# Reordering work across the engines at three hand-offs: end of cross-attention with context pooling, the per-batch projection pipeline, and the first-layer weight split of the expert tiles

A Trainium2 kernel in raw Bass, reviewed for correctness before it was run.

## The reference

~~~python
import numpy as np
import jax
import jax.numpy as jnp
def _softmax(x, axis=-1):
    return jax.nn.softmax(x, axis=axis)
def _gelu(x):
    return jax.nn.gelu(x, approximate=True)
def _silu(x):
    return jax.nn.silu(x)
def _sigmoid(x):
    return jax.nn.sigmoid(x)
def _layernorm(x, axis=-1, eps=1e-05):
    m = jnp.mean(x, axis=axis, keepdims=True)
    v = jnp.var(x, axis=axis, keepdims=True)
    return (x - m) / jnp.sqrt(v + eps)
def _scatter_add(tgt, idx, src, axis=0):
    return tgt.at[idx].add(src)
def _segment_sum(src, seg, n):
    return jax.ops.segment_sum(src, seg, n)
kernel_name = 'mk_flamingo_gated_d1_seqx_r2_1efce2'
def setup_inputs(seed: int=0):
    np.random.seed(seed)
    _w = jnp.asarray
    def _rec_inputs():
        import jax
        import jax.numpy as jnp
        _rk = jax.random.key(seed)
        x = 7.22e-05 + 1 * jax.random.normal(jax.random.fold_in(_rk, 1), (16, 100, 512), jnp.float32)
        _lenS = 100 - jax.random.randint(jax.random.fold_in(_rk, 7), (16,), 0, max(1, 100 // 4) + 1, jnp.int32)
        _lenS2 = 722 - jax.random.randint(jax.random.fold_in(_rk, 8), (16,), 0, max(1, 722 // 4) + 1, jnp.int32)
        _ctx_1024P = jax.random.normal(jax.random.fold_in(_rk, 11), (16, 16, 512), jnp.float32)
        _ctx_1024c = jax.random.dirichlet(jax.random.fold_in(_rk, 511), 0.3 * jnp.ones((16,), jnp.float32), (16, 722))
        _ctx_1024t = jnp.einsum('bsk,bkd->bsd', _ctx_1024c, _ctx_1024P)
        _ctx_1024t = _ctx_1024t * jax.lax.rsqrt(jnp.mean(jnp.square(_ctx_1024t)) + 1e-12) * 0.953939
        ctx_1024 = -0.000514642 + 1.00011 * (_ctx_1024t + 0.3 * jax.random.normal(jax.random.fold_in(_rk, 611), (16, 722, 512), jnp.float32))
        _g = jax.random.normal(jax.random.fold_in(_rk, 9001), (2, 1), jnp.float32)
        _g = jnp.sign(_g) * jnp.maximum(jnp.abs(_g), 1.0) + (_g == 0) * 1.0
        g_xattn = _g[0]
        g_ffn = _g[1]
        return (x, ctx_1024, g_xattn, g_ffn)
    x, ctx_1024, g_xattn, g_ffn = _rec_inputs()
    def _L0_xattn_setup():
        import jax, jax.numpy as jnp
        import numpy as np
        B, L_ENC, L_DEC, D = (16, 256, 128, 512)
        key = jax.random.key(seed)
        k1, k2, k3, k4, k5, k6 = jax.random.split(key, 6)
        encoder_hc = jax.random.normal(k1, (B, L_ENC, D), dtype=jnp.float32)
        decoder_hq = jax.random.normal(k2, (B, L_DEC, D), dtype=jnp.float32)
        w_sim = jax.random.normal(k3, (3 * D,), dtype=jnp.float32) * 0.02
        b_sim = jax.random.normal(k4, (1,), dtype=jnp.float32) * 0.02
        W_qv = jax.random.normal(k5, (4 * D, D), dtype=jnp.float32) * 0.02
        b_qv = jax.random.normal(k6, (D,), dtype=jnp.float32) * 0.02
        return {'encoder_hc': encoder_hc, 'decoder_hq': decoder_hq, 'w_sim': w_sim, 'b_sim': b_sim, 'W_qv': W_qv, 'b_qv': b_qv}
    _L0_xattn_all = _L0_xattn_setup()
    _L0_xattn_in = {k: v for k, v in _L0_xattn_all.items() if k in ('w_sim', 'b_sim', 'W_qv', 'b_qv')}
    del _L0_xattn_all
    def _L0_ffn_setup():
        import jax, jax.numpy as jnp
        import numpy as np
        import math
        D = 512
        H = 16
        E = 8
        TOPK = 2
        LAT = D // 2
        KPH = LAT // H
        HD = D // H
        def _forward(hs, q_w, q_b, k_w, k_b, v_w, v_b, o_w, o_b, router_w, router_b, w1, b1, w2, b2):
            B, S, _ = hs.shape
            Q = (hs @ q_w + q_b).reshape(B, S, H, HD).transpose(0, 2, 1, 3)
            K = (hs @ k_w + k_b).reshape(B, S, H, KPH).transpose(0, 2, 1, 3)
            V = (hs @ v_w + v_b).reshape(B, S, H, KPH).transpose(0, 2, 1, 3)
            scores = jnp.einsum('bhsk,bhtk->bhst', Q[..., :KPH], K) / math.sqrt(KPH)
            attn = jax.nn.softmax(scores, axis=-1)
            ao = jnp.einsum('bhst,bhtv->bhsv', attn, V)
            ao = ao.transpose(0, 2, 1, 3).reshape(B, S, H * KPH)
            ao = jnp.concatenate([ao, jnp.zeros((B, S, D - LAT), ao.dtype)], axis=-1)
            mla_out = ao @ o_w + o_b
            probs = jax.nn.softmax(mla_out @ router_w + router_b, axis=-1)
            topw, topi = jax.lax.top_k(probs, TOPK)
            topw = topw / (topw.sum(-1, keepdims=True) + 1e-08)
            combine = jnp.sum(jax.nn.one_hot(topi, E, dtype=probs.dtype) * topw[..., None], axis=-2)
            h1 = jnp.einsum('bsd,edf->ebsf', mla_out, w1) + b1[:, None, None, :]
            h1 = jax.nn.gelu(h1, approximate=False)
            h2 = jnp.einsum('ebsf,efd->ebsd', h1, w2) + b2[:, None, None, :]
            moe_out = jnp.einsum('bse,ebsd->bsd', combine, h2)
            return hs + 0.3 * moe_out
        key = jax.random.key(seed)
        ks = jax.random.split(key, 16)
        s = 0.02
        inp = {'hidden_states': jax.random.normal(ks[0], (2, 1024, D), jnp.float32), 'q_w': jax.random.normal(ks[1], (D, D), jnp.float32) * s, 'q_b': jnp.zeros((D,), jnp.float32), 'k_w': jax.random.normal(ks[2], (D, LAT), jnp.float32) * s, 'k_b': jnp.zeros((LAT,), jnp.float32), 'v_w': jax.random.normal(ks[3], (D, LAT), jnp.float32) * s, 'v_b': jnp.zeros((LAT,), jnp.float32), 'o_w': jax.random.normal(ks[4], (D, D), jnp.float32) * s, 'o_b': jnp.zeros((D,), jnp.float32), 'router_w': jax.random.normal(ks[5], (D, E), jnp.float32) * s, 'router_b': jnp.zeros((E,), jnp.float32), 'w1': jax.random.normal(ks[6], (E, D, 2 * D), jnp.float32) * s, 'b1': jnp.zeros((E, 2 * D), jnp.float32), 'w2': jax.random.normal(ks[7], (E, 2 * D, D), jnp.float32) * s, 'b2': jnp.zeros((E, D), jnp.float32)}
        return inp
    _L0_ffn_all = _L0_ffn_setup()
    _L0_ffn_in = {k: v for k, v in _L0_ffn_all.items() if k in ('q_w', 'q_b', 'k_w', 'k_b', 'v_w', 'v_b', 'o_w', 'o_b', 'router_w', 'router_b', 'w1', 'b1', 'w2', 'b2')}
    del _L0_ffn_all
    return {'x': x, 'ctx_1024': ctx_1024, 'g_xattn': g_xattn, 'g_ffn': g_ffn, 'L0_xattn_w_sim': _L0_xattn_in['w_sim'], 'L0_xattn_b_sim': _L0_xattn_in['b_sim'], 'L0_xattn_W_qv': _L0_xattn_in['W_qv'], 'L0_xattn_b_qv': _L0_xattn_in['b_qv'], 'L0_ffn_q_w': _L0_ffn_in['q_w'], 'L0_ffn_q_b': _L0_ffn_in['q_b'], 'L0_ffn_k_w': _L0_ffn_in['k_w'], 'L0_ffn_k_b': _L0_ffn_in['k_b'], 'L0_ffn_v_w': _L0_ffn_in['v_w'], 'L0_ffn_v_b': _L0_ffn_in['v_b'], 'L0_ffn_o_w': _L0_ffn_in['o_w'], 'L0_ffn_o_b': _L0_ffn_in['o_b'], 'L0_ffn_router_w': _L0_ffn_in['router_w'], 'L0_ffn_router_b': _L0_ffn_in['router_b'], 'L0_ffn_w1': _L0_ffn_in['w1'], 'L0_ffn_b1': _L0_ffn_in['b1'], 'L0_ffn_w2': _L0_ffn_in['w2'], 'L0_ffn_b2': _L0_ffn_in['b2']}
def reference(x, ctx_1024, g_xattn, g_ffn, L0_xattn_w_sim, L0_xattn_b_sim, L0_xattn_W_qv, L0_xattn_b_qv, L0_ffn_q_w, L0_ffn_q_b, L0_ffn_k_w, L0_ffn_k_b, L0_ffn_v_w, L0_ffn_v_b, L0_ffn_o_w, L0_ffn_o_b, L0_ffn_router_w, L0_ffn_router_b, L0_ffn_w1, L0_ffn_b1, L0_ffn_w2, L0_ffn_b2):
    import jax
    import jax.numpy as jnp
    def _L0_xattn_ref(encoder_hc, decoder_hq, w_sim, b_sim, W_qv, b_qv):
        import jax, jax.numpy as jnp
        import numpy as np
        B, L_ENC, L_DEC, D = (16, 256, 128, 512)
        d = encoder_hc.shape[-1]
        w1, w2, w3 = (w_sim[:d], w_sim[d:2 * d], w_sim[2 * d:])
        Sim = (encoder_hc @ w1)[:, :, None] + (decoder_hq @ w2)[:, None, :] + jnp.einsum('bid,bjd->bij', encoder_hc * w3, decoder_hq) + b_sim[0]
        A = jax.nn.softmax(Sim, axis=2)
        hq_hat = jnp.einsum('bij,bjd->bid', A, decoder_hq)
        Batt = jax.nn.softmax(jnp.max(Sim, axis=2), axis=1)
        hc_bar = jnp.einsum('bi,bid->bd', Batt, encoder_hc)[:, None, :]
        hc_hat = jnp.broadcast_to(hc_bar, encoder_hc.shape)
        feats = jnp.concatenate([encoder_hc, hq_hat, encoder_hc * hq_hat, encoder_hc * hc_hat], axis=-1)
        hcq = feats @ W_qv + b_qv
        return hcq
    def _L0_ffn_ref(hidden_states, q_w, q_b, k_w, k_b, v_w, v_b, o_w, o_b, router_w, router_b, w1, b1, w2, b2):
        import jax, jax.numpy as jnp
        import numpy as np
        import math
        D = 512
        H = 16
        E = 8
        TOPK = 2
        LAT = D // 2
        KPH = LAT // H
        HD = D // H
        def _forward(hs, q_w, q_b, k_w, k_b, v_w, v_b, o_w, o_b, router_w, router_b, w1, b1, w2, b2):
            B, S, _ = hs.shape
            Q = (hs @ q_w + q_b).reshape(B, S, H, HD).transpose(0, 2, 1, 3)
            K = (hs @ k_w + k_b).reshape(B, S, H, KPH).transpose(0, 2, 1, 3)
            V = (hs @ v_w + v_b).reshape(B, S, H, KPH).transpose(0, 2, 1, 3)
            scores = jnp.einsum('bhsk,bhtk->bhst', Q[..., :KPH], K) / math.sqrt(KPH)
            attn = jax.nn.softmax(scores, axis=-1)
            ao = jnp.einsum('bhst,bhtv->bhsv', attn, V)
            ao = ao.transpose(0, 2, 1, 3).reshape(B, S, H * KPH)
            ao = jnp.concatenate([ao, jnp.zeros((B, S, D - LAT), ao.dtype)], axis=-1)
            mla_out = ao @ o_w + o_b
            probs = jax.nn.softmax(mla_out @ router_w + router_b, axis=-1)
            topw, topi = jax.lax.top_k(probs, TOPK)
            topw = topw / (topw.sum(-1, keepdims=True) + 1e-08)
            combine = jnp.sum(jax.nn.one_hot(topi, E, dtype=probs.dtype) * topw[..., None], axis=-2)
            h1 = jnp.einsum('bsd,edf->ebsf', mla_out, w1) + b1[:, None, None, :]
            h1 = jax.nn.gelu(h1, approximate=False)
            h2 = jnp.einsum('ebsf,efd->ebsd', h1, w2) + b2[:, None, None, :]
            moe_out = jnp.einsum('bse,ebsd->bsd', combine, h2)
            return hs + 0.3 * moe_out
        return _forward(hidden_states, q_w, q_b, k_w, k_b, v_w, v_b, o_w, o_b, router_w, router_b, w1, b1, w2, b2)
    x = x + jnp.tanh(g_xattn[0]) * _L0_xattn_ref(_layernorm(x, axis=-1), ctx_1024, L0_xattn_w_sim, L0_xattn_b_sim, L0_xattn_W_qv, L0_xattn_b_qv)
    x = x + jnp.tanh(g_ffn[0]) * _L0_ffn_ref(_layernorm(x, axis=-1), L0_ffn_q_w, L0_ffn_q_b, L0_ffn_k_w, L0_ffn_k_b, L0_ffn_v_w, L0_ffn_v_b, L0_ffn_o_w, L0_ffn_o_b, L0_ffn_router_w, L0_ffn_router_b, L0_ffn_w1, L0_ffn_b1, L0_ffn_w2, L0_ffn_b2)
    return x
_drawn_inputs = setup_inputs
def setup_inputs(seed=0):
    import zlib
    import numpy as np
    out = dict(_drawn_inputs(seed))
    spreads = {'L0_ffn_q_b': (0.0, 0.8),
     'L0_ffn_k_b': (0.0, 0.8),
     'L0_ffn_v_b': (0.0, 0.1),
     'L0_ffn_o_b': (0.0, 0.1),
     'L0_ffn_router_b': (0.0, 0.1),
     'L0_ffn_b1': (0.0, 0.1),
     'L0_ffn_b2': (0.0, 0.1)}
    factors = {'L0_xattn_b_qv': 3.996, 'L0_ffn_q_w': 8.0, 'L0_ffn_k_w': 8.0, 'L0_ffn_w1': 2.874}
    for name, (base, spread) in spreads.items():
        noise = np.random.default_rng([zlib.crc32(name.encode()), seed]).standard_normal(out[name].shape)
        drawn = base * np.exp(spread * noise) if base else spread * noise
        out[name] = jnp.asarray(drawn.astype(out[name].dtype))
    for name, factor in factors.items():
        out[name] = (out[name] * factor).astype(out[name].dtype)
    return out
~~~

## The kernel before

This version passed the check below.

Parts that the change does not touch are left out, as marked.

~~~python
from collections import namedtuple
from contextlib import ExitStack
import numpy as np
import concourse.bass as bass
from concourse import mybir
F32 = mybir.dt.float32
F32R = mybir.dt.float32r
U32 = mybir.dt.uint32
ALU = mybir.AluOpType
ACT = mybir.ActivationFunctionType
AX = mybir.AxisListType
P = 128
B, S, D = 16, 100, 512
C = 722
KC = D // P
JC = -(-C // P)
JREST = C - (JC - 1) * P
NF = 3 * KC
NS = 2 * KC
H, KPH = 16, 16
LAT = H * KPH
HB = P // KPH
NB = LAT // P
HD = D // H
E, FF = 8, 2 * D
FC = FF // P
EPS = 1e-5
TOP = 2
TR = 256
TW = TR // P
NT = (TOP * B * S + E * (TR - 1)) // TR
NTE = -(-B * S // TR)
NG = 8
LIST = B * S + TR + 64
CLEARS = 12
CLEAR_ROWS = E * LIST // P // CLEARS
Stages = namedtuple("Stages", "cur prev route place ahead")
def chunk_rows(j):
    return P if j < JC - 1 else JREST
def apart(eng, done):
    eng.wait_ge(done, 1)
def over_batches(eng, step):
    step(0, 0)
    step(1, 1)
    with eng.Fori(1, B // 2 - 1) as i:
        step(2 * i, 0)
        step(2 * i + 1, 1)
    step(B - 2, 0)
    step(B - 1, 1)
def over_tiles(eng, step):
    with eng.Fori(0, NT // 2 - 1) as i:
        step(2 * i, 0, True)
        step(2 * i + 1, 1, True)
    step(NT - 2, 0, True)
    step(NT - 1, 1, False)
def over_attend_steps(eng, step):
# ... lines 57 to 65 left out
def build(nc, x, ctx_1024, g_xattn, g_ffn, w_sim, b_sim, W_qv, b_qv, q_w, q_b, k_w, k_b, v_w, v_b, o_w, o_b,
          router_w, router_b, w1, b1, w2, b2, out):
    stack = ExitStack()
    with stack:
        base = -(-nc.sbuf_base // 32) * 32
        cursor = [base]
        def place(name, shape, dt=F32):
            size = int(np.prod(shape[1:])) * 4
            t = nc.alloc_sbuf_tensor_at(name, shape, dt, offset=cursor[0])
            cursor[0] += -(-size // 32) * 32
            return t
        def sem(name):
            return stack.enter_context(nc.semaphore(name))
        ident = place("ident", [P, P])
        ones = place("ones", [P, P])
        head_mask = place("head_mask", [P, HB])
        iota_e = place("iota_e", [P, E])
# ... lines 83 to 94 left out
        rowsim_all = place("rowsim_all", [S, B])
        rmax = place("rmax", [S, B])
        pool_max = place("pool_max", [B, 1])
        pool_maxb = place("pool_maxb", [B, S])
        pool_e = place("pool_e", [S, B])
        pool_w = place("pool_w", [S, B])
        psum_row = place("psum_row", [S, 1])
# ... lines 102 to 161 left out
        V = [place(f"V{i}", [S, H, KPH + 1]) for i in range(2)]
# ... lines 163 to 218 left out
        lists = nc.dram_tensor("lists", [E * LIST, D], F32).ap()
        tile_out = nc.dram_tensor("tile_out", [NT * TR, D], F32).ap()
        b1_rows = nc.dram_tensor("b1_rows", [E, P, FC], F32).ap()
        bank = [stack.enter_context(nc.psum_tensor(f"bank{i}", [P, 512], F32)) for i in range(6)]
        pair = stack.enter_context(nc.psum_tensor("pair", [P, 2, 512], F32))
# ... lines 224 to 259 left out
        hq_ps = sem("hq_ps")
        hq_sb = sem("hq_sb")
        pool_a = sem("pool_a")
        pool_b = sem("pool_b")
        pool_c = sem("pool_c")
        pool_exp = sem("pool_exp")
        pool_d = sem("pool_d")
        pool_ps = sem("pool_ps")
        diag_done = sem("diag_done")
        eb_done = sem("eb_done")
# ... lines 270 to 344 left out
        mTl_done = sem("mTl_done")
        w1h_done = sem("w1h_done")
        w1l_done = sem("w1l_done")
        w2h_done = sem("w2h_done")
        w2l_done = sem("w2l_done")
# ... lines 350 to 363 left out
        N_CONSTS = 3 + E + H
        N_CROSS = 6
        NPOOL = 17
        N_ATTW = 3 * KC + 1
        @block.sync
        def _(sp):
            with nc.allow_non_contiguous_dma(reason="short vectors laid over partitions"):
# ... lines 371 to 385 left out
                def load_ctx(b, p):
                    full = (JC - 1) * P
                    even = JREST - JREST % 16
                    for half, done in enumerate((hq_half, hq_ps)):
                        cols = slice(half * D // 2, (half + 1) * D // 2)
                        if not (isinstance(b, int) and b < 2):
                            sp.wait_ge(done, b - 1)
                        sp.dma_start(ctx[p][:, 0:JC - 1, cols],
# ... lines 394 to 467 left out
                def tile(t, p, more):
                    if more:
                        e = tile_expert(t + 1)
                        sp.wait_ge(xT_ps, TW * (t + 1))
                        load_rows(t + 1)
                        sp.wait_ge(w1l_done, (t + 1) * FC)
                        load_w1(e)
                        sp.wait_ge(y_sb, TW * t + 2)
# ... lines 476 to 488 left out
        def _(pool):
            n = 0
            def own(ins):
# ... lines 492 to 494 left out
                pool.wait_ge(pool_const, n)
            own(pool.memset(ident[:, :], 0.0))
            own(pool.affine_select(out=ident[:, :], in_=ident[:, :], compare_op=ALU.not_equal, fill=1.0, base=0,
                                   pattern=[[-1, P]], channel_multiplier=1))
            own(pool.memset(ones[:, :], 1.0))
            own(pool.memset(minus_half[:, :], -0.5))
            own(pool.memset(head_mask[:, :], 1.0))
# ... lines 502 to 505 left out
            own(pool.iota(iota_e[:, :], pattern=[[1, E]], base=0, channel_multiplier=0,
                          allow_small_or_imprecise_dtypes=True))
            own(pool.memset(before[:, :], 1.0))
            own(pool.affine_select(out=before[:, :], in_=before[:, :], compare_op=ALU.is_gt, fill=0.0, base=0,
# ... lines 510 to 513 left out
            for dst, count, step in ((tile_row, NTE, TR), (list_row, E, LIST), (tile_no, NT, 1)):
                own(pool.iota(dst[:, :], pattern=[[step, count]], base=0, channel_multiplier=0,
                              allow_small_or_imprecise_dtypes=True))
            own(pool.memset(run[:, :], 0.0))
            own(pool.memset(zeros[:, :], 0.0))
# ... lines 519 to 558 left out
        def _(act):
            act.wait_ge(cross_consts_loaded, N_CROSS * 16)
            act.preload_act_table(ACT.Exp)
            act.activation(tg[:, :], g_b[:, :], ACT.Tanh).then_inc(gate_done, 1)
            def evac_ctxT(nb, chunks):
# ... lines 564 to 570 left out
            def cross(b, p):
                last = isinstance(b, int) and b == B - 1
                apart(act, pool_const)
                act.wait_ge(max_done, b + 1)
                act.wait_ge(probT_ps, 2 * b)
                act.activation(prob[:, :].rearrange("s (u n) -> s u n", u=2), pair[0:S, :, 0:C // 2], ACT.Exp,
                               bias=nmax_all[:, bass.ds(b, 1)],
                               accum_out=psum_row[:, :]).then_inc(exp_done, 1)
                if not last:
                    evac_ctxT(b + 1, (0, 2))
                for u in range(2):
                    act.wait_ge(probT_ps, 2 * b + u + 1)
                    act.wait_ge(hq_ps, b)
                    act.activation(probT[:, 3 * u:3 * u + 2, :],
                                   pair[:, u, 0:2 * S].rearrange("p (c s) -> p c s", c=2), ACT.Copy)
                    r = chunk_rows(3 * u + 2)
                    act.activation(probT[0:r, 3 * u + 2, :], pair[0:r, u, 2 * S:3 * S], ACT.Copy) \
                        .then_inc(probT_sb, 1)
                if not last:
                    evac_ctxT(b + 1, (4,))
                apart(act, pool_const)
                act.wait_ge(hq_ps, b + 1)
                act.activation(fT[:, b, KC:2 * KC, :], bank[5][:, 0:KC * S].rearrange("p (c s) -> p c s", c=KC),
                               ACT.Copy).then_inc(hq_sb, 1)
            over_batches(act, cross)
            act.wait_ge(pool_c, 1)
            act.activation(pool_e[:, :], pool_e[:, :], ACT.Exp).then_inc(pool_exp, 1)
            def round_first(nb, q):
                if not (isinstance(nb, int) and nb < 2):
                    act.wait_ge(y_done, nb - 1)
                apart(act, pool_const)
                act.wait_ge(hq_sb, nb + 1)
                act.activation(fh[q][:, 0:2 * KC, :], fT[:, nb, :, :], ACT.Copy).then_inc(fh_lowhalf, 1)
            def scale_w(nb, q):
                act.wait_ge(hcb_done, nb + 1)
                if not (isinstance(nb, int) and nb == 0):
                    act.wait_ge(Wel_done, KC * nb)
                for c in range(KC):
                    act.activation(We[:, c, :], W_bar[:, c, :], ACT.Copy, scale=hcb[q][:, c:c + 1]) \
                        .then_inc(W_scaled, 1)
            def round_second(nb, q):
                act.wait_ge(prod_done, nb + 1)
                act.activation(fh[q][:, 2 * KC:NF, :], prod[:, :, :], ACT.Copy).then_inc(fh_highhalf, 1)
            act.wait_ge(pool_d, 1)
# ... lines 615 to 618 left out
            def project(b, p):
                if not (isinstance(b, int) and b == 0):
                    act.wait_ge(y_done, b)
                for c in range(KC):
                    act.wait_ge(We_done, KC * b + c + 1)
                    act.activation(Weh[:, c, :], We[:, c, :], ACT.Copy).then_inc(Weh_done, 1)
                if not (isinstance(b, int) and b == B - 1):
                    round_first(b + 1, 1 - p)
                    scale_w(b + 1, 1 - p)
# ... lines 628 to 634 left out
            def exponentials(t, u):
                act.wait_ge(sub_done, 2 * t + u + 1)
                act.activation(att[u][:, :, :], att[u][:, :, :], ACT.Exp, scale=float(KPH) ** -0.5) \
                    .then_inc(att_exp, 1)
            def hsT_to_sbuf(b):
# ... lines 640 to 643 left out
            def attend(t, p, do):
# ... lines 645 to 650 left out
                if do.route:
                    act.wait_ge(neg_top_done, t - 1)
                    act.activation(rp[:, :], logit[:, :], ACT.Exp, bias=neg_top[:, :], accum_out=esum[:, :]) \
                        .then_inc(router_exp, 1)
                if do.prev:
                    attT_to_sbuf(t - 1, 1)
                if do.cur:
                    exponentials(t, 0)
                if do.prev:
                    act.wait_ge(aoT_ps, t)
                    act.activation(aoT[:, :, :], aoT_bank.rearrange("p (g s) -> p g s", g=NB), ACT.Copy) \
                        .then_inc(aoT_sb, 1)
                if do.ahead:
                    hsT_to_sbuf(t + 1)
                if do.cur:
                    exponentials(t, 1)
            over_attend_steps(act, attend)
            act.sem_inc(gelu_done, 2)
            act.preload_act_table(ACT.Gelu)
            for i in range(2):
                act.wait_ge(scattered[i], TOP * (B // 2) * 16)
            def high_w1(t):
                act.wait_ge(raw1_loaded, (t + 1) * 16)
                act.wait_ge(h_ps, t * FC + 1)
                for i in range(FC):
                    act.activation(w1h[:, i // 2, (i % 2) * D:(i % 2 + 1) * D], raw1[:, i, :], ACT.Copy) \
                        .then_inc(w1h_done, 1)
            def high_rows(t, p):
                act.wait_ge(xT_ps, TW * (t + 1))
                for w in range(TW):
                    act.activation(mTh[p][:, :, w * P:(w + 1) * P], bank[2 + w][:, :].rearrange("p (c n) -> p c n", c=KC),
                                   ACT.Copy).then_inc(mTh_done, 1)
            high_w1(0)
            high_rows(0, 0)
            def tile(t, p, more):
                act.wait_ge(bias_loaded[p], (t - p) * 16 + 32)
                act.wait_ge(raw2_loaded, (t + 1) * 16)
                act.wait_ge(o_ps, TW * t + 1)
                for f in range(FC):
                    act.activation(w2h[:, f, :], raw2[:, f, :], ACT.Copy).then_inc(w2h_done, 1)
                    act.wait_ge(h_ps, t * FC + f + 2)
                    act.wait_ge(h1l_done, t * FC + f + 1)
                    act.activation(h1f[f % 2][:, :], bank[f % 2][:, 0:TR], ACT.Gelu, bias=b1_t[p][:, f:f + 1]) \
                        .then_inc(gelu_done, 1)
                if more:
                    high_rows(t + 1, 1 - p)
                    high_w1(t + 1)
            over_tiles(act, tile)
        @block.tensor
        def _(pe):
            pe.wait_ge(pool_const, NPOOL)
            def hc_transposes(nb):
                pe.wait_ge(hc_ready, nb + 1)
                pe.wait_ge(aT_ready, nb)
                for c in range(KC):
                    t = nc.tensor.transpose(bank[0][:, c * S:(c + 1) * S], hc[:, c * P:(c + 1) * P], ident[0:S, 0:S])
                t.then_inc(hcT_ps, 1)
            def ctx_transposes(nb, p, chunks):
                pe.wait_ge(ctx_loaded[p], (nb - p) * 48 + 96)
                for j in chunks:
                    r = chunk_rows(j)
                    pe.wait_ge(ctxT_odd if j % 2 else ctxT_even, nb * (JC // 2) + j // 4)
                    for c in range(KC):
                        t = nc.tensor.transpose(bank[1 + j % 4][:, c * P:c * P + r], ctx[p][0:r, j, c * P:(c + 1) * P],
                                                ident[0:r, 0:r])
                    t.then_inc(ctxT_ps, 1)
            ctx_transposes(0, 0, range(JC))
            hc_transposes(0)
            def cross(b, p):
                last = isinstance(b, int) and b == B - 1
                pe.wait_ge(aT_ready, b + 1)
                pe.wait_ge(ctxT_even, (b + 1) * (JC // 2))
# ... lines 723 to 728 left out
                t.then_inc(sim_done, 1)
                if not last:
                    ctx_transposes(b + 1, 1 - p, range(4))
                    hc_transposes(b + 1)
                pe.wait_ge(prob_done, b + 1)
                for u in range(2):
                    for i in range(3):
                        j = 3 * u + i
                        r = chunk_rows(j)
                        t = nc.tensor.transpose(pair[0:r, u, i * S:(i + 1) * S], prob[:, j * P:j * P + r],
                                                ident[0:S, 0:S])
                    t.then_inc(probT_ps, 1)
                if not last:
                    ctx_transposes(b + 1, 1 - p, range(4, JC))
                pe.wait_ge(probT_sb, 2 * b + 2)
                pe.wait_ge(hq_sb, b)
                for c in range(KC):
                    for j in range(JC):
                        r = chunk_rows(j)
                        t = nc.tensor.matmul(bank[5][:, c * S:(c + 1) * S], ctx[p][0:r, j, c * P:(c + 1) * P],
                                             probT[0:r, j, :], start=(j == 0), stop=(j == JC - 1))
                    if c == KC // 2 - 1:
                        t.then_inc(hq_half, 1)
                t.then_inc(hq_ps, 1)
            over_batches(pe, cross)
            pe.wait_ge(pool_a, 1)
            nc.tensor.transpose(bank[0][0:B, 0:S], rmax[:, :], ident[0:S, 0:S]).then_inc(pool_ps, 1)
            pe.wait_ge(pool_b, 1)
            nc.tensor.transpose(bank[0][0:S, 0:B], pool_maxb[:, :], ident[0:B, 0:B]).then_inc(pool_ps, 1)
            pe.wait_ge(pool_exp, 1)
            nc.tensor.matmul(bank[0][:, 0:B], ones[0:S, :], pool_e[:, :], start=True, stop=True).then_inc(pool_ps, 1)
            def weights_of(nb):
                pe.wait_ge(diag_done, nb + 1)
                nc.tensor.matmul(bank[2][:, 0:S], ones[0:S, :], diag[:, :], start=True, stop=True).then_inc(eb_done, 1)
            weights_of(0)
            def project(b, p):
                pe.wait_ge(w_split, 2 * NS)
                pe.wait_ge(fh_highhalf, b + 1)
                pe.wait_ge(fl_highhalf, b + 1)
                if not (isinstance(b, int) and b < 2):
                    pe.wait_ge(y_biased, b - 1)
                for k in (*range(KC, NF), *range(KC)):
                    if k == KC + 2 and not (isinstance(b, int) and b == B - 1):
                        weights_of(b + 1)
                    if k >= KC:
                        wh, wl = Wh[:, k - KC, :], Wl[:, k - KC, :]
                    else:
                        pe.wait_ge(Weh_done, KC * b + k + 1)
                        pe.wait_ge(Wel_done, KC * b + k + 1)
                        wh, wl = Weh[:, k, :], Wel[:, k, :]
                    nc.tensor.matmul(bank[p][0:S, :], fl[p][:, k, :], wh, start=(k == KC), stop=False)
                    nc.tensor.matmul(bank[p][0:S, :], fh[p][:, k, :], wl, start=False, stop=False)
                    t = nc.tensor.matmul(bank[p][0:S, :], fh[p][:, k, :], wh, start=False, stop=(k == KC - 1))
                t.then_inc(y_done, 1)
            over_batches(pe, project)
            def att_transposes(b, u):
                pe.wait_ge(att_exp, 2 * b + u + 1)
                if not (isinstance(b, int) and b == 0 and u == 0):
                    pe.wait_ge(attT_sb, 2 * b + u)
                for h in range(HB):
                    m = nc.tensor.transpose(pair[0:S, h // 4, (h % 4) * S:(h % 4 + 1) * S], att[u][:, h, :],
                                            ident[0:S, 0:S])
                m.then_inc(attT_ps, 1)
            def scores(t, u):
                pe.wait_ge(q_sb, t + 1)
                pe.wait_ge(k_sb, 2 * t + u + 1)
                for i in range(2):
                    m = nc.tensor.matmul(bank[2 * u + i][0:S, 0:4 * S], qT[:, u, :],
                                         KTm[:, u, 4 * i:4 * i + 4, :].rearrange("p h s -> p (h s)"),
                                         start=True, stop=True)
                m.then_inc(sc_ps, 1)
            def mix(b, p, u):
                pe.wait_ge(attT_sb, 2 * b + u + 1)
                for h in range(HB * u, HB * (u + 1)):
                    m = nc.tensor.matmul(ao_bank[:, h * (KPH + 1):(h + 1) * (KPH + 1)], attT[u][:, h % HB, :],
                                         V[p][:, h, :], start=True, stop=True)
                return m
            def hs_transposes(b):
                pe.wait_ge(hs_ready, b + 1)
                if not (isinstance(b, int) and b == 0):
                    pe.wait_ge(q_sb, b)
                    pe.wait_ge(k_sb, 2 * b)
                for c in range(KC):
                    m = nc.tensor.transpose(bank[4][:, c * S:(c + 1) * S], hs[:, c * P:(c + 1) * P], ident[0:S, 0:S])
                m.then_inc(hsT_ps, 1)
            hs_transposes(0)
            def attend(t, p, do):
# ... lines 816 to 823 left out
                if do.route:
                    pe.wait_ge(mla_sb, t - 1)
                    for c in range(KC):
                        m = nc.tensor.transpose(bank[0][:, c * S:(c + 1) * S], mla[p][:, c * P:(c + 1) * P],
                                                ident[0:S, 0:S])
                    m.then_inc(mT_ps, 1)
                if do.prev:
# ... lines 831 to 865 left out
                if do.prev:
# ... lines 867 to 869 left out
                    for g in range(NB):
                        m = nc.tensor.transpose(aoT_bank[:, g * S:(g + 1) * S],
                                                ao[:, g * HB:(g + 1) * HB, :].rearrange("s h k -> s (h k)"),
                                                ident[0:S, 0:S])
                    m.then_inc(aoT_ps, 1)
                if do.ahead:
                    hs_transposes(t + 1)
                if do.route:
                    pe.wait_ge(chosen_done, t - 1)
                    pe.wait_ge(lg_sb, t - 1)
                    if do.cur:
                        pe.wait_ge(sub_done, 2 * t + 1)
                    nc.tensor.matmul(rank_bank[:, 0:E], before[0:S, 0:S], chosen[:, :], start=True, stop=True)
                    nc.tensor.matmul(rank_bank[:, E:2 * E], ones[0:S, 0:S], chosen[:, :], start=True, stop=True) \
                        .then_inc(rank_ps, 1)
                if do.prev:
# ... lines 886 to 889 left out
                        m = nc.tensor.matmul(bank[0][0:S, :], aoT[:, g, :], wo[:, g, :], start=(g == 0),
                                             stop=(g == NB - 1))
                    m.then_inc(mla_ps, 1)
            over_attend_steps(pe, attend)
            pe.sem_inc(h_ps, 1)
            pe.sem_inc(o_ps, 1)
            def rows_of(t):
                pe.wait_ge(xs_loaded, (t + 1) * 16)
                for w in range(TW):
                    for c in range(KC):
                        m = nc.tensor.transpose(bank[2 + w][:, c * P:(c + 1) * P], xs[:, w, c * P:(c + 1) * P],
                                                ident[:, :])
                    m.then_inc(xT_ps, 1)
            rows_of(0)
            def tile(t, p, more):
                pe.wait_ge(mTh_done, TW * (t + 1))
                pe.wait_ge(mTl_done, TW * (t + 1))
                pe.wait_ge(w1h_done, FC * (t + 1))
                pe.wait_ge(w1l_done, FC * (t + 1))
                for f in range(FC):
                    pe.wait_ge(gelu_done, t * FC + f + 1)
                    for c in range(KC):
                        wh, wl = (w[:, c, f * P:(f + 1) * P] for w in (w1h, w1l))
                        nc.tensor.matmul(bank[f % 2][:, 0:TR], wl, mTh[p][:, c, :], start=(c == 0), stop=False)
                        nc.tensor.matmul(bank[f % 2][:, 0:TR], wh, mTl[p][:, c, :], start=False, stop=False)
                        m = nc.tensor.matmul(bank[f % 2][:, 0:TR], wh, mTh[p][:, c, :], start=False,
                                             stop=(c == KC - 1))
                    m.then_inc(h_ps, 1)
                if more:
                    rows_of(t + 1)
                for w in range(TW):
                    pe.wait_ge(y_sb, TW * t + w + 1)
                    for f in range(FC):
                        if w == 0:
                            pe.wait_ge(h1l_done, t * FC + f + 3)
                            pe.wait_ge(w2l_done, t * FC + f + 2)
                        hh, hl = (h[:, f, w * P:(w + 1) * P] for h in (h1h, h1l))
                        nc.tensor.matmul(bank[4 + w][:, :], hl, w2h[:, f, :], start=(f == 0), stop=False)
# ... lines 928 to 932 left out
        def _(dve):
# ... lines 934 to 983 left out
            def cross(b, p):
                last = isinstance(b, int) and b == B - 1
                if not last:
                    next_hc(b + 1)
                apart(dve, pool_const)
                dve.wait_ge(sim_done, b + 1)
                dve.tensor_reduce(nmax_all[:, bass.ds(b, 1)], pair[0:S, :, 0:C // 2], axis=AX.XY, op=ALU.max,
                                  negate=True).then_inc(max_done, 1)
                if not last:
                    odd_ctxT(b + 1, (1,))
                dve.wait_ge(exp_done, b + 1)
                dve.reciprocal(prob_inv[:, :], psum_row[:, :]).then_inc(inv_done, 1)
                dve.wait_ge(inv_done, b + 1)
                dve.tensor_scalar(prob[:, :], prob[:, :], prob_inv[:, :], None, ALU.mult).then_inc(prob_done, 1)
                if not last:
                    next_aT(b + 1)
                    odd_ctxT(b + 1, (3, 5))
                if isinstance(b, int) and b == 0:
                    first_stats(4, B)
                    dve.wait_ge(rstd_done, 2)
            over_batches(dve, cross)
            own(dve.tensor_tensor(rmax[:, :], rowsim_all[:, :], nmax_all[:, :], ALU.subtract))
            dve.tensor_scalar(rmax[:, :], rmax[:, :], b_sim_b[0:S, :], None, ALU.add).then_inc(pool_a, 1)
            dve.wait_ge(pool_ps, 1)
            own(dve.tensor_reduce(pool_max[:, :], bank[0][0:B, 0:S], axis=AX.X, op=ALU.max))
            dve.tensor_copy(pool_maxb[:, :], pool_max[:, :].to_broadcast([B, S])).then_inc(pool_b, 1)
            dve.wait_ge(pool_ps, 2)
            dve.tensor_tensor(pool_e[:, :], rmax[:, :], bank[0][0:S, 0:B], ALU.subtract).then_inc(pool_c, 1)
            dve.wait_ge(pool_ps, 3)
            own(dve.reciprocal(pool_w[:, :], bank[0][0:S, 0:B]))
            dve.tensor_tensor(pool_w[:, :], pool_w[:, :], pool_e[:, :], ALU.mult).then_inc(pool_d, 1)
            dve.wait_ge(pool_d, 1)
            def diag_of(nb):
                dve.wait_ge(eb_done, nb)
                dve.tensor_scalar(diag[:, :], ident[0:S, 0:S], pool_w[:, bass.ds(nb, 1)], None, ALU.mult) \
                    .then_inc(diag_done, 1)
            def mean_row(nb, q):
                dve.wait_ge(eb_done, nb + 1)
                dve.tensor_tensor(scaled[:, :, :], fT[:, nb, 0:KC, :], bank[2][:, 0:S].rearrange("p (o s) -> p o s", o=1)
                                  .to_broadcast([P, KC, S]), ALU.mult).then_inc(scaled_done, 1)
                dve.wait_ge(scaled_done, nb + 1)
                dve.tensor_reduce(hcb[q][:, :], scaled[:, :, :], axis=AX.X, op=ALU.add).then_inc(hcb_done, 1)
            def features(nb, q):
                dve.wait_ge(fh_highhalf, nb)
                dve.wait_ge(fl_highhalf, nb)
                dve.tensor_tensor(prod[:, :, :], fT[:, nb, 0:KC, :], fT[:, nb, KC:2 * KC, :], ALU.mult) \
                    .then_inc(prod_done, 1)
                dve.wait_ge(fh_lowhalf, nb + 1)
                dve.tensor_tensor(fl[q][:, 0:2 * KC, :], fT[:, nb, :, :], fh[q][:, 0:2 * KC, :].bitcast(F32),
                                  ALU.subtract).then_inc(fl_lowhalf, 1)
                dve.wait_ge(fh_highhalf, nb + 1)
                dve.tensor_tensor(fl[q][:, 2 * KC:NF, :], prod[:, :, :], fh[q][:, 2 * KC:NF, :].bitcast(F32),
                                  ALU.subtract).then_inc(fl_highhalf, 1)
            dve.wait_ge(hq_sb, B)
            diag_of(0)
            mean_row(0, 0)
            features(0, 0)
            dve.wait_ge(bqv_loaded, 16)
            dve.wait_ge(gate_done, 1)
            def next_hs(t):
                if not (isinstance(t, int) and t == 0):
                    dve.wait_ge(hsT_ps, t)
                normalise(hs[:, :], t, hs_ready)
                dve.wait_ge(hs_ready, t + 1)
                dve.scalar_tensor_tensor(x_all[:, t, :], hs[:, :], tg[0:S, 1:2], x_all[:, t, :], ALU.mult, ALU.add) \
                    .then_inc(base_done, 1)
            def residual(b, p):
                dve.wait_ge(y_done, b + 1)
                dve.tensor_tensor(y_b[:, :], bank[p][0:S, :], b_qv_b[:, :], ALU.add).then_inc(y_biased, 1)
                dve.wait_ge(y_biased, b + 1)
                dve.scalar_tensor_tensor(x_all[:, b, :], y_b[:, :], tg[0:S, 0:1], x_all[:, b, :], ALU.mult, ALU.add) \
                    .then_inc(x1_done, 1)
                apart(dve, pool_const)
                dve.wait_ge(x1_done, b + 1)
                dve.bn_stats(stats[:, b, :], x_all[:, b, :]).then_inc(stats2_done, 1)
            def project(b, p):
                if not (isinstance(b, int) and b == B - 1):
                    diag_of(b + 1)
                    mean_row(b + 1, 1 - p)
                for c in range(KC):
                    dve.wait_ge(Weh_done, KC * b + c + 1)
                    dve.tensor_tensor(Wel[:, c, :], We[:, c, :], Weh[:, c, :].bitcast(F32), ALU.subtract) \
                        .then_inc(Wel_done, 1)
                if not (isinstance(b, int) and b == 0):
                    residual(b - 1, 1 - p)
                if not (isinstance(b, int) and b == B - 1):
                    features(b + 1, 1 - p)
                if isinstance(b, int) and b == B - 2:
                    dve.wait_ge(stats2_done, B // 2)
                    row_stats(0, B // 2)
            over_batches(dve, project)
            dve.wait_ge(y_done, B)
            dve.wait_ge(rstd_done, 3)
            next_hs(0)
            residual(B - 1, 1)
            dve.wait_ge(stats2_done, B)
            dve.wait_ge(consts_loaded, N_CONSTS * 16)
            row_stats(B // 2, B)
            for i in range(2):
                ins = dve.memset(V[i][:, :, KPH:KPH + 1], 1.0)
            ins.then_inc(dve_step, 1)
            n += 1
            dve.wait_ge(attb_loaded, 32)
            dve.wait_ge(rstd_done, 4)
            def softmax_shift(t, u):
# ... lines 1089 to 1093 left out
                dve.wait_ge(smax_done, 2 * t + u + 1)
                if not (isinstance(t, int) and t == 0):
                    dve.wait_ge(attT_ps, 2 * t - 1 + u)
                for i in range(2):
# ... lines 1098 to 1101 left out
            def attend(t, p, do):
                if do.route:
                    dve.wait_ge(mla_ps, t - 1)
                    if not (isinstance(t, int) and t < 4):
                        dve.wait_ge(scattered[p], TOP * 8 * (t - 2 - p))
                    dve.tensor_tensor(mla[p][:, :], bank[0][0:S, :], o_b_b[:, :], ALU.add).then_inc(mla_sb, 1)
# ... lines 1108 to 1144 left out
            def route(b):
                dve.wait_ge(lg_sb, b + 1)
                dve.tensor_reduce(neg_top[:, :], logit[:, :], axis=AX.X, op=ALU.max, negate=True) \
                    .then_inc(neg_top_done, 1)
                dve.wait_ge(router_exp, b + 1)
# ... lines 1150 to 1223 left out
            own(dve.tensor_scalar(from_list[0:S, :], tile_expert[0:S, :], float(LIST), None, ALU.mult))
            own(dve.tensor_tensor(tile_rows[0:S, :], tile_rows[0:S, :], from_list[0:S, :], ALU.add))
            dve.tensor_copy(plan_i[0:1, 0:NT], tile_expert[0:1, :])
            dve.tensor_copy(plan_i[0:1, NT:2 * NT], tile_rows[0:1, :]).then_inc(plan_done, 1)
            own(dve.tensor_scalar(offset[0:S, :], start[0:S, :], float(TR), None, ALU.mult))
            own(dve.tensor_tensor(offset[0:S, :], offset[0:S, :], list_row[0:S, :], ALU.subtract))
            own(dve.tensor_tensor(plan_y[:, :, :], onehot[:, :, :, :].rearrange("s b k e -> s (b k) e"),
                                  each(offset[0:S, :], [S, B * TOP, E]), ALU.mult))
            own(dve.tensor_reduce(y_row[:, :, :].rearrange("s b k -> s (b k)"), plan_y[:, :, :], axis=AX.X, op=ALU.add))
            own(dve.tensor_tensor(y_row[:, :, :], y_row[:, :, :], x_row[:, :, :], ALU.add))
            dve.tensor_copy(y_row_i[:, :, :].rearrange("s n o -> s (n o)"),
                            y_row[:, :, :].rearrange("s b k -> s (b k)")).then_inc(y_index_done, 1)
            dve.sem_inc(h1l_done, 2)
            for i in range(2):
                dve.wait_ge(scattered[i], TOP * (B // 2) * 16)
            dve.sem_inc(w2l_done, 1)
            dve.sem_inc(y_sb, 2)
            def low_w1(t, i):
                dve.wait_ge(w1h_done, t * FC + i + 1)
                part = (i // 2, slice((i % 2) * D, (i % 2 + 1) * D))
                dve.tensor_tensor(w1l[:, part[0], part[1]], raw1[:, i, :], w1h[:, part[0], part[1]].bitcast(F32),
                                  ALU.subtract).then_inc(w1l_done, 1)
            def low_rows(t, p):
                for w in range(TW):
                    cols = slice(w * P, (w + 1) * P)
                    dve.wait_ge(mTh_done, TW * t + w + 1)
                    dve.tensor_tensor(mTl[p][:, :, cols], bank[2 + w][:, :].rearrange("p (c n) -> p c n", c=KC),
                                      mTh[p][:, :, cols].bitcast(F32), ALU.subtract).then_inc(mTl_done, 1)
            def output(t, p, w, first):
                dve.wait_ge(o_ps, TW * t + w + 2)
                if first:
                    dve.wait_ge(bias_loaded[p], (t - p) * 16 + 32)
                else:
                    dve.wait_ge(out_tile_stored[w], t * 16)
                dve.tensor_tensor(y_t[w][:, :], bank[4 + w][:, :], b2_t[p][:, :], ALU.add).then_inc(y_sb, 1)
            for i in range(FC):
                low_w1(0, i)
            low_rows(0, 0)
            def tile(t, p, more):
                for f in range(FC):
                    dve.wait_ge(w2h_done, t * FC + f + 1)
                    dve.tensor_tensor(w2l[:, f, :], raw2[:, f, :], w2h[:, f, :].bitcast(F32), ALU.subtract) \
                        .then_inc(w2l_done, 1)
                    dve.wait_ge(gelu_done, t * FC + f + 3)
                    dve.tensor_copy(h1h[:, f, :], h1f[f % 2][:, :]).then_inc(h1h_done, 1)
                    dve.wait_ge(h1h_done, t * FC + f + 1)
                    dve.tensor_tensor(h1l[:, f, :], h1f[f % 2][:, :], h1h[:, f, :].bitcast(F32), ALU.subtract) \
                        .then_inc(h1l_done, 1)
                if more:
                    low_rows(t + 1, 1 - p)
                for w in range(TW):
                    if more:
                        for i in range(w * FC // TW, (w + 1) * FC // TW):
                            low_w1(t + 1, i)
                    output(t, p, w, isinstance(t, int) and t == 0)
            over_tiles(dve, tile)
            for b in range(B):
# ... lines 1281 to 1287 left out
_FFN = ["q_w", "q_b", "k_w", "k_b", "v_w", "v_b", "o_w", "o_b", "router_w", "router_b", "w1", "b1", "w2", "b2"]
_INS = ["x", "ctx_1024", "g_xattn", "g_ffn"] + ["L0_xattn_" + n for n in ("w_sim", "b_sim", "W_qv", "b_qv")] \
    + ["L0_ffn_" + n for n in _FFN]
_OUTS = [((B, S, D), "float32")]
def kernel(**inputs):
# ... lines 1293 to 1298 left out
    for name in _INS:
        a = _np.ascontiguousarray(inputs[name])
        arrays[f"in_{name}_dram"] = a
        args.append(nc.dram_tensor(f"in_{name}_dram", a.shape, _mybir.dt.from_np(a.dtype), kind="ExternalInput").ap())
    for i, (shape, dtype) in enumerate(_OUTS):
        dt = _mybir.dt.from_np(_np.dtype(dtype))
        args.append(nc.dram_tensor(f"out_{i}_dram", shape, dt, kind="ExternalOutput").ap())
# ... lines 1306 to 1309 left out
~~~

## The change

The change removes stalls at three hand-offs. The pooling softmax's three TensorE steps are threaded between the last batch's `hq` matmul groups, with the matching exponential moved into ScalarE's last cross step. In the projection loop the diagonal for the pooling weights is built one batch earlier, so `weights_of(b + 1)` can run at the head of `project(b)`, and `features` runs ahead of `residual`. In the expert tiles `w1` is split in the order given by `W1_ORDER`, first column half then second, so TensorE can start once half of the weights are ready; the first row tile is also rounded before the weights.

~~~diff
--- before.py
+++ after.py
@@ -30,8 +30,9 @@
 TW = TR // P
 NT = (TOP * B * S + E * (TR - 1)) // TR
 NTE = -(-B * S // TR)
 NG = 8
+W1_ORDER = (*range(0, FC, 2), *range(1, FC, 2))
 LIST = B * S + TR + 64
 CLEARS = 12
 CLEAR_ROWS = E * LIST // P // CLEARS
 Stages = namedtuple("Stages", "cur prev route place ahead")
@@ -587,15 +588,16 @@
                     act.activation(probT[0:r, 3 * u + 2, :], pair[0:r, u, 2 * S:3 * S], ACT.Copy) \
                         .then_inc(probT_sb, 1)
                 if not last:
                     evac_ctxT(b + 1, (4,))
+                else:
+                    act.wait_ge(pool_c, 1)
+                    act.activation(pool_e[:, :], pool_e[:, :], ACT.Exp).then_inc(pool_exp, 1)
                 apart(act, pool_const)
                 act.wait_ge(hq_ps, b + 1)
                 act.activation(fT[:, b, KC:2 * KC, :], bank[5][:, 0:KC * S].rearrange("p (c s) -> p c s", c=KC),
                                ACT.Copy).then_inc(hq_sb, 1)
             over_batches(act, cross)
-            act.wait_ge(pool_c, 1)
-            act.activation(pool_e[:, :], pool_e[:, :], ACT.Exp).then_inc(pool_exp, 1)
             def round_first(nb, q):
                 if not (isinstance(nb, int) and nb < 2):
                     act.wait_ge(y_done, nb - 1)
                 apart(act, pool_const)
@@ -671,18 +673,18 @@
                 act.wait_ge(scattered[i], TOP * (B // 2) * 16)
             def high_w1(t):
                 act.wait_ge(raw1_loaded, (t + 1) * 16)
                 act.wait_ge(h_ps, t * FC + 1)
-                for i in range(FC):
+                for i in W1_ORDER:
                     act.activation(w1h[:, i // 2, (i % 2) * D:(i % 2 + 1) * D], raw1[:, i, :], ACT.Copy) \
                         .then_inc(w1h_done, 1)
             def high_rows(t, p):
                 act.wait_ge(xT_ps, TW * (t + 1))
                 for w in range(TW):
                     act.activation(mTh[p][:, :, w * P:(w + 1) * P], bank[2 + w][:, :].rearrange("p (c n) -> p c n", c=KC),
                                    ACT.Copy).then_inc(mTh_done, 1)
+            high_rows(0, 0)
             high_w1(0)
-            high_rows(0, 0)
             def tile(t, p, more):
                 act.wait_ge(bias_loaded[p], (t - p) * 16 + 32)
                 act.wait_ge(raw2_loaded, (t + 1) * 16)
                 act.wait_ge(o_ps, TW * t + 1)
@@ -698,8 +700,19 @@
             over_tiles(act, tile)
         @block.tensor
         def _(pe):
             pe.wait_ge(pool_const, NPOOL)
+            def pool_step(n):
+                if n == 1:
+                    pe.wait_ge(pool_a, 1)
+                    nc.tensor.transpose(bank[0][0:B, 0:S], rmax[:, :], ident[0:S, 0:S]).then_inc(pool_ps, 1)
+                elif n == 2:
+                    pe.wait_ge(pool_b, 1)
+                    nc.tensor.transpose(bank[0][0:S, 0:B], pool_maxb[:, :], ident[0:B, 0:B]).then_inc(pool_ps, 1)
+                else:
+                    pe.wait_ge(pool_exp, 1)
+                    nc.tensor.matmul(bank[0][:, 0:B], ones[0:S, :], pool_e[:, :], start=True, stop=True) \
+                        .then_inc(pool_ps, 1)
             def hc_transposes(nb):
                 pe.wait_ge(hc_ready, nb + 1)
                 pe.wait_ge(aT_ready, nb)
                 for c in range(KC):
@@ -742,22 +755,18 @@
                     ctx_transposes(b + 1, 1 - p, range(4, JC))
                 pe.wait_ge(probT_sb, 2 * b + 2)
                 pe.wait_ge(hq_sb, b)
                 for c in range(KC):
+                    if last and c > 0:
+                        pool_step(c)
                     for j in range(JC):
                         r = chunk_rows(j)
                         t = nc.tensor.matmul(bank[5][:, c * S:(c + 1) * S], ctx[p][0:r, j, c * P:(c + 1) * P],
                                              probT[0:r, j, :], start=(j == 0), stop=(j == JC - 1))
                     if c == KC // 2 - 1:
                         t.then_inc(hq_half, 1)
                 t.then_inc(hq_ps, 1)
             over_batches(pe, cross)
-            pe.wait_ge(pool_a, 1)
-            nc.tensor.transpose(bank[0][0:B, 0:S], rmax[:, :], ident[0:S, 0:S]).then_inc(pool_ps, 1)
-            pe.wait_ge(pool_b, 1)
-            nc.tensor.transpose(bank[0][0:S, 0:B], pool_maxb[:, :], ident[0:B, 0:B]).then_inc(pool_ps, 1)
-            pe.wait_ge(pool_exp, 1)
-            nc.tensor.matmul(bank[0][:, 0:B], ones[0:S, :], pool_e[:, :], start=True, stop=True).then_inc(pool_ps, 1)
             def weights_of(nb):
                 pe.wait_ge(diag_done, nb + 1)
                 nc.tensor.matmul(bank[2][:, 0:S], ones[0:S, :], diag[:, :], start=True, stop=True).then_inc(eb_done, 1)
             weights_of(0)
@@ -766,11 +775,11 @@
                 pe.wait_ge(fh_highhalf, b + 1)
                 pe.wait_ge(fl_highhalf, b + 1)
                 if not (isinstance(b, int) and b < 2):
                     pe.wait_ge(y_biased, b - 1)
+                if not (isinstance(b, int) and b == B - 1):
+                    weights_of(b + 1)
                 for k in (*range(KC, NF), *range(KC)):
-                    if k == KC + 2 and not (isinstance(b, int) and b == B - 1):
-                        weights_of(b + 1)
                     if k >= KC:
                         wh, wl = Wh[:, k - KC, :], Wl[:, k - KC, :]
                     else:
                         pe.wait_ge(Weh_done, KC * b + k + 1)
@@ -903,11 +912,12 @@
             rows_of(0)
             def tile(t, p, more):
                 pe.wait_ge(mTh_done, TW * (t + 1))
                 pe.wait_ge(mTl_done, TW * (t + 1))
-                pe.wait_ge(w1h_done, FC * (t + 1))
-                pe.wait_ge(w1l_done, FC * (t + 1))
                 for f in range(FC):
+                    if f % (FC // 2) == 0:
+                        pe.wait_ge(w1h_done, FC * t + f + FC // 2)
+                        pe.wait_ge(w1l_done, FC * t + f + FC // 2)
                     pe.wait_ge(gelu_done, t * FC + f + 1)
                     for c in range(KC):
                         wh, wl = (w[:, c, f * P:(f + 1) * P] for w in (w1h, w1l))
                         nc.tensor.matmul(bank[f % 2][:, 0:TR], wl, mTh[p][:, c, :], start=(c == 0), stop=False)
@@ -1033,12 +1043,13 @@
                                   ALU.subtract).then_inc(fl_lowhalf, 1)
                 dve.wait_ge(fh_highhalf, nb + 1)
                 dve.tensor_tensor(fl[q][:, 2 * KC:NF, :], prod[:, :, :], fh[q][:, 2 * KC:NF, :].bitcast(F32),
                                   ALU.subtract).then_inc(fl_highhalf, 1)
-            dve.wait_ge(hq_sb, B)
             diag_of(0)
             mean_row(0, 0)
+            dve.wait_ge(hq_sb, B)
             features(0, 0)
+            diag_of(1)
             dve.wait_ge(bqv_loaded, 16)
             dve.wait_ge(gate_done, 1)
             def next_hs(t):
                 if not (isinstance(t, int) and t == 0):
@@ -1057,18 +1068,19 @@
                 dve.wait_ge(x1_done, b + 1)
                 dve.bn_stats(stats[:, b, :], x_all[:, b, :]).then_inc(stats2_done, 1)
             def project(b, p):
                 if not (isinstance(b, int) and b == B - 1):
-                    diag_of(b + 1)
                     mean_row(b + 1, 1 - p)
                 for c in range(KC):
                     dve.wait_ge(Weh_done, KC * b + c + 1)
                     dve.tensor_tensor(Wel[:, c, :], We[:, c, :], Weh[:, c, :].bitcast(F32), ALU.subtract) \
                         .then_inc(Wel_done, 1)
+                if not (isinstance(b, int) and b == B - 1):
+                    features(b + 1, 1 - p)
+                if not (isinstance(b, int) and b >= B - 2):
+                    diag_of(b + 2)
                 if not (isinstance(b, int) and b == 0):
                     residual(b - 1, 1 - p)
-                if not (isinstance(b, int) and b == B - 1):
-                    features(b + 1, 1 - p)
                 if isinstance(b, int) and b == B - 2:
                     dve.wait_ge(stats2_done, B // 2)
                     row_stats(0, B // 2)
             over_batches(dve, project)
@@ -1237,10 +1249,11 @@
             for i in range(2):
                 dve.wait_ge(scattered[i], TOP * (B // 2) * 16)
             dve.sem_inc(w2l_done, 1)
             dve.sem_inc(y_sb, 2)
-            def low_w1(t, i):
-                dve.wait_ge(w1h_done, t * FC + i + 1)
+            def low_w1(t, n):
+                i = W1_ORDER[n]
+                dve.wait_ge(w1h_done, t * FC + n + 1)
                 part = (i // 2, slice((i % 2) * D, (i % 2 + 1) * D))
                 dve.tensor_tensor(w1l[:, part[0], part[1]], raw1[:, i, :], w1h[:, part[0], part[1]].bitcast(F32),
                                   ALU.subtract).then_inc(w1l_done, 1)
             def low_rows(t, p):
@@ -1255,11 +1268,11 @@
                     dve.wait_ge(bias_loaded[p], (t - p) * 16 + 32)
                 else:
                     dve.wait_ge(out_tile_stored[w], t * 16)
                 dve.tensor_tensor(y_t[w][:, :], bank[4 + w][:, :], b2_t[p][:, :], ALU.add).then_inc(y_sb, 1)
+            low_rows(0, 0)
             for i in range(FC):
                 low_w1(0, i)
-            low_rows(0, 0)
             def tile(t, p, more):
                 for f in range(FC):
                     dve.wait_ge(w2h_done, t * FC + f + 1)
                     dve.tensor_tensor(w2l[:, f, :], raw2[:, f, :], w2h[:, f, :].bitcast(F32), ALU.subtract) \
~~~

## The check

The check is the build for the chip, then a run in the instruction-level simulator with its race detector on. The run must end, and the outputs must be finite and agree with the reference within bounds. The ways it can end:

A. it passes
B. a data race: two accesses to the same memory (SBUF, PSUM or DRAM) that nothing orders, a PSUM bank conflict among them
C. a semaphore race: a wait that different increments can meet, or an increment or clear that is not ordered with a wait and can change what the wait sees
D. deadlock or hang: instructions wait on each other for ever, whether the build finds the cycle, the simulator stops, or the run times out
E. NaN or inf turns up in an output or on the way
F. wrong values: finite, but they differ from the reference by more than the check allows
G. a read of memory that was never written or still holds another tile's data, or an access out of bounds
H. the build refuses the kernel: no space, an operand or instruction that the hardware rules do not allow, or a check of the builder such as low-precision accumulation
I. the chip stops the program with an error

## The review, before the run

**Pooling inside the last cross step.** TensorE runs `pool_step(1..3)` before column groups c = 1, 2, 3.
- The chain is `pool_a` (VectorE, after its own last cross step), `pool_ps` 1, `pool_b`, `pool_ps` 2, `pool_c`, `pool_exp` (ScalarE), `pool_ps` 3.
- ScalarE waits on `pool_c` before it waits on `hq_ps`. `pool_c` needs only TensorE steps 1 and 2, which need nothing further from ScalarE. There is no cycle.
- `bank[0]` last held the transposed `hc`. `pe.wait_ge(aT_ready, b + 1)` closes that reader, and each later rewrite waits on the VectorE or ScalarE step that follows the read.
- Each `bank[5]` group is closed (`stop=(j == JC - 1)`) before a pool step, and pool steps write another bank. `t` is not rebound, so `hq_half` and `hq_ps` still sit on the right matmuls.

**`dve.wait_ge(hq_sb, B)` moved below `mean_row(0, 0)`.** `pool_ps` 3 no longer proves that the c = 3 matmuls are finished.
- Of `fT`, `mean_row(0)` reads only `fT[:, nb, 0:KC, :]`. It waits for `eb_done` 1, which TensorE raises after those matmuls.
- `features(0)` still follows the `hq_sb` wait.
- Only `diag` is written while group c = 3 may still read `ctx[1]` and `probT`. That is a race only if `diag` shares bytes with one of them. The placement lines are not shown.

**`diag` and `bank[2]`.**
- VectorE's order is now diag 0, mean 0, diag 1, then in `project(b)` mean b+1 and diag b+2.
- `weights_of(n)` needs `diag_done` n+1, and diag n follows mean n-1, whose `scaled_done` wait proves that `bank[2]` was read.
- `diag_of(n)` waits `eb_done` n, so the matmul that read the old diagonal is finished.
- Diagonals 0 and 1 come before the loop, and 2 to 15 come from b = 0 to 13. That makes 16, each once. The largest dynamic index is 13 + 2 = 15, inside `pool_w`.

**`features` ahead of `residual`.** `residual(b - 1)` used to prove `y_done` b before `fl[1-p]` was overwritten.
- The proof now comes through ScalarE. `features(b + 1)` waits `fh_lowhalf` b+2, and `round_first(b + 1)` waits `y_done` b before raising it.
- For nb = 1 there is no such wait, but that is the first use of `fl[1]`.
- `prod` is guarded by `fh_highhalf`. `hcb[q]` is guarded because the earlier `Weh_done` waits lie after ScalarE's `scale_w` of two batches back.

**Projection deadlock.**
- `project(b)` on TensorE needs features b, diag b+1 and `y_biased` b-1. All three come from VectorE's `project(b - 1)` or earlier.
- VectorE's `mean_row(b + 1)` needs `eb_done` b+2, which TensorE raises at the head of `project(b)`.
- Traced for b = 0, 1 and 2, and at 14 and 15: no cycle.

**First-layer weights.**
- `W1_ORDER` is 0, 2, 4, 6, 1, 3, 5, 7. Slice i goes to chunk `i // 2`, half `i % 2`, so four increments finish columns 0–511 for all four chunks. Those are exactly what f = 0–3 read.
- TensorE waits for 8t+4 at f = 0 and 8t+8 at f = 4. `low_w1` uses the same order and count.
- The half being written is disjoint from the half being read.
- Rewriting for t+1 waits `h_ps` 8(t+1)+1, which covers all eight groups including the initial increment. `raw1` is reloaded only after all eight `w1l_done`.

**Rows first.**
- `high_rows(0, 0)` needs only `xT_ps`, which comes after TensorE's attend phase. `low_rows` waits `mTh_done` for each half, so ScalarE and VectorE read different banks.
- The next write of banks 2 and 3 still waits `mTh_done` and `mTl_done`.

Shapes, dtypes and arithmetic are unchanged. No new uninitialised read appears.

**Least trust:** the early `diag_of(0)`, and any omitted line that uses `pool_ps` or `pool_d` as a sign that the cross phase has ended.

A 0.86, B 0.06, C 0.01, D 0.03, E 0.005, F 0.01, G 0.005, H 0.015, I 0.005

Forecast: A

## The result

The version passed the check.

## Which parts matter

Each of these was run through the same check:

- the change without its part at lines 702 to 746 (from `def hc_transposes(nb):`) of the kernel before: deadlocked ("DeadlockException: Deadlock detected! / simulate(): machine quiescent with 23 timeline(s) still parked — deadlock: /   core 0 I-1309: parked on SemWait { wait: SyncWait { sync_type: semaphore, id: 141, ant_name: Some("pool_c"), wait_mode: sem_ge_imm, wait_value: Some(1), wait_reg: None }, receive_overhead_ns: 8 }")
- the change without its part at lines 754 to 910 (from `pe.wait_ge(pool_a, 1)`) of the kernel before: failed with a data race ("PsumBankConflict: PSUM bank conflict (core 0): DVE READ(bank0) and the earlier PE WRITE(bank0) both use PSUM bank 0, partitions 0-31, and nothing orders them: the earlier instruction is PE instruction #1062 and engine DVE is only synchronized with PE instructions through #1053. Two engines may not access one 2048-byte PSUM bank within the same 32-partition quadrant at the same time, reads included and whether or not their bytes overlap (here partitions 0-127 on PE and 0-99 on DVE): the bank is one single-ported RAM per partition and the hardware does not")

## Why

The review's reading that the change holds is borne out by the pass. The two runs with a part left out bear only on the pooling hand-off.

**Pooling chain.** In code order, ScalarE's last `cross` step reaches `act.wait_ge(pool_c, 1)` before `act.wait_ge(hq_ps, b + 1)`. VectorE, after `over_batches(dve, cross)`, raises `pool_a`, then passes `dve.wait_ge(pool_ps, 1)`, then `dve.wait_ge(pool_ps, 2)`, and only then raises `pool_c`. TensorE issues steps 1 to 3 before groups c = 1, 2, 3, ahead of the `hq_ps` increment. So ScalarE waits for VectorE, VectorE for TensorE, and TensorE only for steps already reachable.

The slip nearby is to keep ScalarE's exponential after the loop, in its old place. ScalarE would then wait for `hq_ps`, while TensorE would stand at `pool_exp` before the c = 3 group that leads to it. That is a deadlock (not run).

**Each pool step exactly once.** Both left-out runs turn on this.

- Lines 702 to 746 insert the definition and the calls. Without them, nothing on TensorE raises `pool_ps`. VectorE stops before `pool_c`, and the tool shows an instruction parked on `pool_c`.
- Lines 754 to 910 include the removal of the old copies. Without that part, the steps run twice. `pool_a`, `pool_b` and `pool_exp` already hold 1, so the second copies wait for nothing.
- The tool reports VectorE synchronised through #1053 and the conflicting write as #1062. Counting one number per transpose or matmul, third step, six matmuls of c = 3 (`JC` is 6), two duplicate transposes and the duplicate matmul make a distance of 9.
- The write covers partitions 0-127, like `bank[0][:, 0:B]`. The read covers 0-99, like `dve.reciprocal(pool_w[:, :], bank[0][0:S, 0:B])`.

**Early `mean_row(0, 0)`.** Of `fT` it reads only the first `KC` chunks, and it waits for `eb_done` 1, which follows the cross matmuls on TensorE. `features(0, 0)` stays behind `dve.wait_ge(hq_sb, B)`.

**`diag` and `bank[2]`.** VectorE's order is diag 0, mean 0, diag 1, then mean b+1 and diag b+2. `dve.wait_ge(eb_done, nb)` protects the old diagonal. Because diag n follows mean n-1, `diag_done` n+1 tells TensorE that `bank[2]` has been read. The guard `b >= B - 2` makes index 15 the last; `b == B - 1` would have let index 16 through (not run).

**`weights_of(b + 1)` at the head.** VectorE's `mean_row(b + 1)` comes before the `Wel_done` increments that TensorE needs for k < `KC`. Placing `weights_of` after the k loop would have closed a cycle (not run).

**Weight halves.** After four increments in `W1_ORDER`, columns 0 to 511 of all four chunks are done, which f = 0 to 3 read. `low_w1` uses the same order. With plain `range(FC)` and the half wait, chunks 2 and 3 would not yet have been ready (not run).

**`features` before `residual`.** `fl[1 - p]` is safe because `fh_lowhalf` follows ScalarE's `act.wait_ge(y_done, nb - 1)`; `nb` = 1 has no such wait but is the first use of `fl[1]`.

**Not settled.** The second left-out run also restored the old place of `weights_of` and the full weight waits. It failed first in `bank[0]`, so it says nothing about those two edits. The VectorE reorderings and `W1_ORDER` were not tested by removal. No timing is shown.

## On a chip

No chip run is shown, so chip timing and the intended saving stay open. The `bank[0]` rule that the simulator enforced matters there too: the PSUM page of the Trainium skill says that two engines on one bank and quadrant at the same time raise an error, let the run finish and mostly return wrong reads. The ordering argued here rests on semaphores and on each engine's code order, not on simulator timing.

## The review in hindsight

The forecast was right. The deciding step was following the pooling chain through three engines and seeing that ScalarE waits on `pool_c` before it waits on the last `hq_ps`, and that `pool_c` needs only TensorE's first two steps. The left-out runs show that inserting TensorE's new steps and removing the old ones belong together; they do not test the order of ScalarE's two waits.

The review also saw that "`pool_ps` 3 no longer proves that the c = 3 matmuls are finished". The second left-out run agrees: its count places the synchronised instruction six matmuls before the end of that group.

One claim was too narrow: "Only `diag` is written while group c = 3 may still read `ctx[1]` and `probT`." VectorE also writes `pool_w` after `pool_ps` 3. Moreover, `pool_max`, `pool_maxb` and `pool_e` are now written while later groups still have to run. In the old order they followed `pool_ps` 1 or 2, hence all the matmuls. The same question about shared bytes applied to them. The passing race check closes it, for `diag` as well.

## What to carry to other kernels

When steps are moved from after a loop into its last trip, check that the old copies are gone: a repeated step finds its semaphores already satisfied and runs unordered. Follow the chain in each engine's code order, and on an engine that supplies a moved step's input, put that work ahead of any wait that the moved step itself holds back. Then list again what the old position proved about finished work, since a semaphore raised earlier proves less.
